# Operand dtypes of the one-hot table lookup: the hi/lo table halves, the one-hot mask, and the residual subtraction

A Trainium2 kernel in raw Bass, reviewed for correctness before it was run.

## The reference

~~~python
import numpy as np
import jax
import jax.numpy as jnp
def _softmax(x, axis=-1):
    return jax.nn.softmax(x, axis=axis)
def _gelu(x):
    return jax.nn.gelu(x, approximate=True)
def _silu(x):
    return jax.nn.silu(x)
def _sigmoid(x):
    return jax.nn.sigmoid(x)
def _layernorm(x, axis=-1, eps=1e-05):
    m = jnp.mean(x, axis=axis, keepdims=True)
    v = jnp.var(x, axis=axis, keepdims=True)
    return (x - m) / jnp.sqrt(v + eps)
def _scatter_add(tgt, idx, src, axis=0):
    return tgt.at[idx].add(src)
def _segment_sum(src, seg, n):
    return jax.ops.segment_sum(src, seg, n)
kernel_name = 'mk_dlrm_tower_d1_rec_r8_9a555a'
def setup_inputs(seed: int=0):
    np.random.seed(seed)
    _w = jnp.asarray
    def _rec_inputs():
        import jax
        import jax.numpy as jnp
        _tk = jax.random.key(seed)
        ids = jnp.stack([jax.random.randint(jax.random.fold_in(_tk, 200 + f), (512,), 0, v, jnp.int32) for f, v in enumerate([125000, 1000, 12500, 12500, 1250, 1000, 1250, 12500, 1000, 1000, 1000, 1250, 1000, 1000, 1000, 12500, 1000, 12500, 1250, 1000, 1250, 12500, 12500, 1250, 1250, 1000])], axis=1)
        tbl_0 = 0.05 * jax.random.normal(jax.random.fold_in(_tk, 500 + 0), (125000, 128), jnp.float32)
        tbl_1 = 0.05 * jax.random.normal(jax.random.fold_in(_tk, 500 + 1), (1000, 128), jnp.float32)
        tbl_2 = 0.05 * jax.random.normal(jax.random.fold_in(_tk, 500 + 2), (12500, 128), jnp.float32)
        tbl_3 = 0.05 * jax.random.normal(jax.random.fold_in(_tk, 500 + 3), (12500, 128), jnp.float32)
        tbl_4 = 0.05 * jax.random.normal(jax.random.fold_in(_tk, 500 + 4), (1250, 128), jnp.float32)
        tbl_5 = 0.05 * jax.random.normal(jax.random.fold_in(_tk, 500 + 5), (1000, 128), jnp.float32)
        tbl_6 = 0.05 * jax.random.normal(jax.random.fold_in(_tk, 500 + 6), (1250, 128), jnp.float32)
        tbl_7 = 0.05 * jax.random.normal(jax.random.fold_in(_tk, 500 + 7), (12500, 128), jnp.float32)
        tbl_8 = 0.05 * jax.random.normal(jax.random.fold_in(_tk, 500 + 8), (1000, 128), jnp.float32)
        tbl_9 = 0.05 * jax.random.normal(jax.random.fold_in(_tk, 500 + 9), (1000, 128), jnp.float32)
        tbl_10 = 0.05 * jax.random.normal(jax.random.fold_in(_tk, 500 + 10), (1000, 128), jnp.float32)
        tbl_11 = 0.05 * jax.random.normal(jax.random.fold_in(_tk, 500 + 11), (1250, 128), jnp.float32)
        tbl_12 = 0.05 * jax.random.normal(jax.random.fold_in(_tk, 500 + 12), (1000, 128), jnp.float32)
        tbl_13 = 0.05 * jax.random.normal(jax.random.fold_in(_tk, 500 + 13), (1000, 128), jnp.float32)
        tbl_14 = 0.05 * jax.random.normal(jax.random.fold_in(_tk, 500 + 14), (1000, 128), jnp.float32)
        tbl_15 = 0.05 * jax.random.normal(jax.random.fold_in(_tk, 500 + 15), (12500, 128), jnp.float32)
        tbl_16 = 0.05 * jax.random.normal(jax.random.fold_in(_tk, 500 + 16), (1000, 128), jnp.float32)
        tbl_17 = 0.05 * jax.random.normal(jax.random.fold_in(_tk, 500 + 17), (12500, 128), jnp.float32)
        tbl_18 = 0.05 * jax.random.normal(jax.random.fold_in(_tk, 500 + 18), (1250, 128), jnp.float32)
        tbl_19 = 0.05 * jax.random.normal(jax.random.fold_in(_tk, 500 + 19), (1000, 128), jnp.float32)
        tbl_20 = 0.05 * jax.random.normal(jax.random.fold_in(_tk, 500 + 20), (1250, 128), jnp.float32)
        tbl_21 = 0.05 * jax.random.normal(jax.random.fold_in(_tk, 500 + 21), (12500, 128), jnp.float32)
        tbl_22 = 0.05 * jax.random.normal(jax.random.fold_in(_tk, 500 + 22), (12500, 128), jnp.float32)
        tbl_23 = 0.05 * jax.random.normal(jax.random.fold_in(_tk, 500 + 23), (1250, 128), jnp.float32)
        tbl_24 = 0.05 * jax.random.normal(jax.random.fold_in(_tk, 500 + 24), (1250, 128), jnp.float32)
        tbl_25 = 0.05 * jax.random.normal(jax.random.fold_in(_tk, 500 + 25), (1000, 128), jnp.float32)
        _rk = jax.random.fold_in(_tk, 7)
        r_dense_x = -0.000514642 + 1.00011 * jax.random.normal(jax.random.fold_in(_rk, 101), (512, 128), jnp.float32)
        W_top1 = 0.0456912 * jax.random.normal(jax.random.fold_in(_tk, 801), (479, 512), jnp.float32)
        W_top2 = 0.0441942 * jax.random.normal(jax.random.fold_in(_tk, 802), (512, 256), jnp.float32)
        W_top3 = 0.0625 * jax.random.normal(jax.random.fold_in(_tk, 803), (256, 1), jnp.float32)
        b_top1 = jnp.zeros((512,), jnp.float32)
        b_top2 = jnp.zeros((256,), jnp.float32)
        return (r_dense_x, ids, tbl_0, tbl_1, tbl_2, tbl_3, tbl_4, tbl_5, tbl_6, tbl_7, tbl_8, tbl_9, tbl_10, tbl_11, tbl_12, tbl_13, tbl_14, tbl_15, tbl_16, tbl_17, tbl_18, tbl_19, tbl_20, tbl_21, tbl_22, tbl_23, tbl_24, tbl_25, W_top1, b_top1, W_top2, b_top2, W_top3)
    r_dense_x, ids, tbl_0, tbl_1, tbl_2, tbl_3, tbl_4, tbl_5, tbl_6, tbl_7, tbl_8, tbl_9, tbl_10, tbl_11, tbl_12, tbl_13, tbl_14, tbl_15, tbl_16, tbl_17, tbl_18, tbl_19, tbl_20, tbl_21, tbl_22, tbl_23, tbl_24, tbl_25, W_top1, b_top1, W_top2, b_top2, W_top3 = _rec_inputs()
    def _L0_rec_setup():
        import jax, jax.numpy as jnp
        import numpy as np
        F = 26
        D = 128
        B = 2048
        _TRIU_I, _TRIU_J = np.triu_indices(F + 1, k=1)
        _TRIU_I = jnp.asarray(_TRIU_I)
        _TRIU_J = jnp.asarray(_TRIU_J)
        key = jax.random.key(seed)
        k1, k2 = jax.random.split(key)
        sparse_x = jax.random.normal(k1, (B, F, D), dtype=jnp.float32)
        dense_x = jax.random.normal(k2, (B, D), dtype=jnp.float32)
        return {'sparse_x': sparse_x, 'dense_x': dense_x}
    _L0_rec_all = _L0_rec_setup()
    _L0_rec_in = {k: v for k, v in _L0_rec_all.items() if k in ()}
    del _L0_rec_all
    return {'r_dense_x': r_dense_x, 'ids': ids, 'tbl_0': tbl_0, 'tbl_1': tbl_1, 'tbl_2': tbl_2, 'tbl_3': tbl_3, 'tbl_4': tbl_4, 'tbl_5': tbl_5, 'tbl_6': tbl_6, 'tbl_7': tbl_7, 'tbl_8': tbl_8, 'tbl_9': tbl_9, 'tbl_10': tbl_10, 'tbl_11': tbl_11, 'tbl_12': tbl_12, 'tbl_13': tbl_13, 'tbl_14': tbl_14, 'tbl_15': tbl_15, 'tbl_16': tbl_16, 'tbl_17': tbl_17, 'tbl_18': tbl_18, 'tbl_19': tbl_19, 'tbl_20': tbl_20, 'tbl_21': tbl_21, 'tbl_22': tbl_22, 'tbl_23': tbl_23, 'tbl_24': tbl_24, 'tbl_25': tbl_25, 'W_top1': W_top1, 'b_top1': b_top1, 'W_top2': W_top2, 'b_top2': b_top2, 'W_top3': W_top3}
def reference(r_dense_x, ids, tbl_0, tbl_1, tbl_2, tbl_3, tbl_4, tbl_5, tbl_6, tbl_7, tbl_8, tbl_9, tbl_10, tbl_11, tbl_12, tbl_13, tbl_14, tbl_15, tbl_16, tbl_17, tbl_18, tbl_19, tbl_20, tbl_21, tbl_22, tbl_23, tbl_24, tbl_25, W_top1, b_top1, W_top2, b_top2, W_top3):
    import jax
    import jax.numpy as jnp
    def _L0_rec_ref(sparse_x, dense_x):
        import jax, jax.numpy as jnp
        import numpy as np
        F = 26
        D = 128
        B = 2048
        _TRIU_I, _TRIU_J = np.triu_indices(F + 1, k=1)
        _TRIU_I = jnp.asarray(_TRIU_I)
        _TRIU_J = jnp.asarray(_TRIU_J)
        combined = jnp.concatenate([sparse_x, dense_x[:, None, :]], axis=1)
        interact = jnp.einsum('bfd,bgd->bfg', combined, combined)
        return interact[:, _TRIU_I, _TRIU_J]
    e = jnp.stack([tbl_0[ids[:, 0]], tbl_1[ids[:, 1]], tbl_2[ids[:, 2]], tbl_3[ids[:, 3]], tbl_4[ids[:, 4]], tbl_5[ids[:, 5]], tbl_6[ids[:, 6]], tbl_7[ids[:, 7]], tbl_8[ids[:, 8]], tbl_9[ids[:, 9]], tbl_10[ids[:, 10]], tbl_11[ids[:, 11]], tbl_12[ids[:, 12]], tbl_13[ids[:, 13]], tbl_14[ids[:, 14]], tbl_15[ids[:, 15]], tbl_16[ids[:, 16]], tbl_17[ids[:, 17]], tbl_18[ids[:, 18]], tbl_19[ids[:, 19]], tbl_20[ids[:, 20]], tbl_21[ids[:, 21]], tbl_22[ids[:, 22]], tbl_23[ids[:, 23]], tbl_24[ids[:, 24]], tbl_25[ids[:, 25]]], axis=1)
    z = _L0_rec_ref(e, r_dense_x)
    z = z.reshape(z.shape[0], -1)
    h = jnp.concatenate([z, r_dense_x], axis=1)
    h = jnp.maximum(h @ W_top1 + b_top1, 0.0)
    h = jnp.maximum(h @ W_top2 + b_top2, 0.0)
    y = h @ W_top3
    return y
_drawn_inputs = setup_inputs
def setup_inputs(seed=0):
    import zlib
    import numpy as np
    out = dict(_drawn_inputs(seed))
    spreads = {'b_top1': (0.0, 0.1), 'b_top2': (0.0, 0.1)}
    factors = {}
    for name, (base, spread) in spreads.items():
        noise = np.random.default_rng([zlib.crc32(name.encode()), seed]).standard_normal(out[name].shape)
        drawn = base * np.exp(spread * noise) if base else spread * noise
        out[name] = jnp.asarray(drawn.astype(out[name].dtype))
    for name, factor in factors.items():
        out[name] = (out[name] * factor).astype(out[name].dtype)
    return out
~~~

## The kernel before

This version passed the check below.

~~~python
from contextlib import ExitStack
import concourse.bass as bass
from concourse import mybir
P = 128
B = 512
D = 128
NTAB = 26
F = NTAB + 1
DENSE = NTAB
PAIRS = F * (F - 1) // 2
N1, N2 = 512, 256
TILES = B // P
S = 32
SLOTS = P // S
BANK = 512
HALF = S // 2
C1, C2 = N1 // P, N2 // P
LOOKUP = [1, 5, 8, 9, 10, 12, 13, 14, 16, 19, 25]
NL = len(LOOKUP)
FULL = 9
LATER_T = 1
VOC = 1000
VC = 8
VK = VOC // VC
VM = VK // 16 * 16
VD = 3
ACHUNKS = [2, 3, 2, 2, 3] + [2] * (NL - 5)
ABEFORE = [sum(ACHUNKS[:_k]) for _k in range(NL + 1)]
AWAY = 3
RAW = 3
WARM = 8
LOC = VC // 2
ROWB = 3
RUN = 2
GATHER = [f for f in range(NTAB) if f not in LOOKUP] + LOOKUP[FULL:]
NGA = len(GATHER)
ORDER = GATHER + LOOKUP[:FULL] + [DENSE]
SLOT_OF = {f: n for n, f in enumerate(ORDER)}
GROUPS = [[4, 4, 4, 3, 2], [4, 4, 4, 3], [4, 4, 4, 3], [4, 4, 4, 2, 1]]
GROUP_AT = [(_t, _g, sum(GROUPS[_t][:_g]), _m) for _t in range(TILES) for _g, _m in enumerate(GROUPS[_t])]
FIRST = [sum(len(_g) for _g in GROUPS[:_t]) for _t in range(TILES + 1)]
GROUPS_AFTER = {2: [0], 3: [1], 4: [2], 5: [3], 6: [4], 7: [5], 8: [6, 7]}
def first_tile(k):
    return 0 if k < FULL else LATER_T
FI = F - 1
GSIZE = [3, 3, 3, 3, 3, 3, 4, 4]
GFROM = [sum(GSIZE[:_g]) for _g in range(len(GSIZE))]
GPITCH = [_a + _m for _a, _m in zip(GFROM, GSIZE)]
GAT = [sum(_m * _p for _m, _p in zip(GSIZE[:_g], GPITCH)) for _g in range(len(GSIZE) + 1)]
ZC = 3
ZK = GAT[-1] // ZC
assert ZK * ZC == GAT[-1] and ZK <= P and sum(GSIZE) == FI
AHALF = 5
JPART = [0, GFROM[2], GFROM[AHALF], FI]
def pair_rows():
    row = {(a, b): a * (2 * F - a - 1) // 2 + b - a - 1 for a in range(F) for b in range(a + 1, F)}
    out = [None] * (ZC * P)
    for g, size in enumerate(GSIZE):
        for m in range(size):
            j = GFROM[g] + m + 1
            for i in range(j):
                c, n = divmod(GAT[g] + m * GPITCH[g] + i, ZK)
                out[c * P + n] = row[tuple(sorted((ORDER[i], ORDER[j])))]
    return out
def build(nc, denseT_in, ids, ids_lookup, tables, W1, W2, b1, b2w3_in, y):
    fp32 = mybir.dt.float32
    fp32r = mybir.dt.float32r
    u32 = mybir.dt.uint32
    i32 = mybir.dt.int32
    i16 = mybir.dt.int16
    ALU = mybir.AluOpType
    ACT = mybir.ActivationFunctionType
    with ExitStack() as ctx:
        def sb(name, shape, dt=fp32):
            return ctx.enter_context(nc.sbuf_tensor(name, shape, dt))
        def ps(name, shape):
            return ctx.enter_context(nc.psum_tensor(name, shape, fp32))
        def sem(name):
            return ctx.enter_context(nc.semaphore(name))
        ids_sb = sb("ids_sb", [P, TILES, NTAB], i32)
        ids_bc = sb("ids_bc", [P, NL, B], i16)
        rows = sb("rows", [P, ROWB, NGA, D])
        ident = sb("ident", [P, P])
        ident_r = sb("ident_r", [P, P], fp32r)
        vnr_i = sb("vnr_i", [P, VC], i32)
        vnr = sb("vnr", [P, VC])
        ids_r = sb("ids_r", [P, TILES], fp32r)
        table_raw = sb("table_raw", [VK, RAW, VC, D])
        table_hi = sb("table_hi", [VK, 2, VC, D], fp32r)
        table_lo = sb("table_lo", [VK, 2, VC, D], fp32r)
        onehot = sb("onehot", [VK, 2, VC, B], fp32r)
        away = sb("away", [VK, 2, AWAY, B])
        featT = sb("featT", [P, TILES, P // RUN, F, RUN])
        denseT = sb("denseT", [P, TILES, P])
        gramT = sb("gramT", [P, FI, S])
        z = sb("z", [P, 2, GAT[-1]])
        zT = sb("zT", [P, ZC, 2, P])
        w1 = sb("w1", [P, ZC + 1, N1])
        w2 = sb("w2", [P, C1, N2])
        b1c = sb("b1c", [P, C1])
        b2w3 = sb("b2w3", [P, 2, N2])
        h1T = sb("h1T", [P, 2, C1, P])
        h2b = sb("h2b", [P, N2])
        h2w = sb("h2w", [P, N2])
        y_sb = sb("y_sb", [P, TILES])
        ps_tp = [ps(f"ps_tp{i}", [P, 4, P]) for i in range(2)]
        ps_gram = ps("ps_gram", [P, 2, BANK])
        ps_z = ps("ps_z", [P, BANK // P, P])
        ps_h1 = [ps(f"ps_h1{i}", [P, TILES, P]) for i in range(2)]
        ps_h2_bank = ps("ps_h2", [P, BANK])
        vnr_ps = ps_h1[1][0:VK, 0, 0:VC]
        last_z = [ps_tp[0][:, 0, :], ps_z[:, 1, :], ps_gram[:, 0, 0:P]]
        ps_h2 = [ps_h2_bank[:, 0:N2]] * (TILES - 1) + [ps_tp[1][:, 0:2, :].rearrange("p a b -> p (a b)")]
        first_bank = [ps_h1[0][:, :, :].rearrange("d t p -> d (t p)"), ps_h2_bank]
        later_bank = [ps_h2_bank, ps_h1[0][:, :, :].rearrange("d t p -> d (t p)")]
        table_bank = [ps_gram[:, k % 2, :] for k in range(FULL)] + later_bank
        ids_in = sem("ids_in")
        bc_in = [sem(f"bc_in_{k}") for k in range(1, NL)]
        ids_r_ready = sem("ids_r_ready")
        first_ids = sem("first_ids")
        dense_in = sem("dense_in")
        dense_used = sem("dense_used")
        w1_in = sem("w1_in")
        w2_in = sem("w2_in")
        small_in = sem("small_in")
        raw_in = [sem(f"raw_in_{i}") for i in range(RAW)]
        ident_zero = sem("ident_zero")
        ident_ready = sem("ident_ready")
        ident_r_ready = sem("ident_r_ready")
        vnr_ready = sem("vnr_ready")
        vnr_copied = sem("vnr_copied")
        rows_in = [[sem(f"rows_in_{t}_{g}") for g in range(len(GROUPS[t]))] for t in range(TILES)]
        hi_done = sem("hi_done")
        lo_done = sem("lo_done")
        onehot_dve = sem("onehot_dve")
        away_done = sem("away_done")
        warm_done = sem("warm_done")
        onehot_act = sem("onehot_act")
        table_done = sem("table_done")
        table_used = sem("table_used")
        group_done = sem("group_done")
        group_used = sem("group_used")
        gram_done = sem("gram_done")
        gramT_done = sem("gramT_done")
        z_done = sem("z_done")
        z_act = sem("z_act")
        ztp_done = sem("ztp_done")
        zT_done = sem("zT_done")
        ztp_last = sem("ztp_last")
        zT_act = sem("zT_act")
        zT_dve = sem("zT_dve")
        h1_done = sem("h1_done")
        h1_relu = sem("h1_relu")
        h2_done = sem("h2_done")
        h2_biased = sem("h2_biased")
        y_ready = sem("y_ready")
        y_out = sem("y_out")
        def square(g):
            return gramT[:, GFROM[g]:GFROM[g] + GSIZE[g], 0:GPITCH[g]]
        def packed(t, g):
            return z[:, t % 2, GAT[g]:GAT[g + 1]].rearrange("p (j i) -> p j i", i=GPITCH[g])
        def ids_ready(k, reader):
            return (first_ids, reader + 1) if k == 0 else (bc_in[k - 1], 16)
        def ids_of(k, reader):
            at = first_tile(k) * P
            return first_bank[reader][0:VK, :] if k == 0 else ids_bc[0:VK, k, at:B]
        block = ctx.enter_context(nc.Block())
        @block.sync
        def _(sp):
            def load_table(k):
                src = tables[LOOKUP[k]].rearrange("(k c) d -> k c d", c=VC)
                if k >= RAW:
                    sp.wait_ge(hi_done, k - RAW + 1)
                    sp.wait_ge(lo_done, 2 * (k - RAW + 1))
                sp.dma_start(table_raw[0:VM, k % RAW], src[0:VM]).then_inc(raw_in[k % RAW], 16)
                sp.dma_start(table_raw[VM:VK, k % RAW], src[VM:VK]).then_inc(raw_in[k % RAW], 16)
            def spread_ids(k):
                sp.dma_start(ids_bc[:, k, :], ids_lookup[:, k * B:(k + 1) * B].broadcast_to([P, B])).then_inc(bc_in[k - 1], 16)
            def load_w1(c):
                sp.dma_start(w1[:, c, :], W1[:, c, :]).then_inc(w1_in, 16)
            def load_w2(c):
                sp.dma_start(w2[:, 2 * c:2 * c + 2, :], W2[:, 2 * c:2 * c + 2, :]).then_inc(w2_in, 16)
            sp.dma_start(ids_sb[:, :, :], ids.rearrange("(p t) f -> p t f", t=TILES)).then_inc(ids_in, 16)
            load_table(0)
            spread_ids(1)
            load_table(1)
            spread_ids(2)
            load_table(2)
            spread_ids(3)
            load_table(3)
            spread_ids(4)
            for k in range(RAW + 1, NL):
                load_table(k)
                if k < NL - 1:
                    spread_ids(k + 1)
                if k == FULL - 2:
                    sp.dma_start(denseT[:, :, :], denseT_in.rearrange("d (t p) -> d t p", p=P)).then_inc(dense_in, 16)
            for c in range(ZC + 1):
                load_w1(c)
            sp.dma_start(b1c[:, :], b1).then_inc(small_in, 16)
            for c in range(C1 // 2):
                load_w2(c)
            sp.dma_start(b2w3[:, :, :].rearrange("p a n -> p (a n)"), b2w3_in.broadcast_to([P, 2 * N2])).then_inc(small_in, 16)
            sp.wait_ge(y_ready, TILES)
            with nc.allow_non_contiguous_dma(reason="four results of a sample row are 16 bytes"):
                sp.dma_start(y.rearrange("(p t) o -> p (t o)", t=TILES), y_sb[:, :]).then_inc(y_out, 16)
            sp.wait_ge(y_out, 16)
        @block.gpsimd
        def _(pool):
            nc.gpsimd.memset(ident[:, :], 0.0).then_inc(ident_zero, 1)
            nc.gpsimd.iota(vnr_i[:, :], pattern=[[1, VC]], base=0, channel_multiplier=VC).then_inc(vnr_ready, 1)
            pool.wait_ge(ident_zero, 1)
            nc.gpsimd.affine_select(out=ident[:, :], in_=ident[:, :], compare_op=ALU.not_equal, fill=1.0,
                                    base=0, pattern=[[-1, P]], channel_multiplier=1).then_inc(ident_ready, 1)
            pool.wait_ge(ids_in, 16)
            for t in range(TILES):
                if t >= ROWB:
                    pool.wait_ge(group_done, FIRST[t - ROWB + 1])
                for g, count in enumerate(GROUPS[t]):
                    at = sum(GROUPS[t][:g])
                    for n in range(at, at + count):
                        f = GATHER[n]
                        nc.gpsimd.indirect_dma_start(
                            out=rows[:, t % ROWB, n, :], out_offset=None, in_=tables[f],
                            in_offset=bass.IndirectOffsetOnAxis(ap=ids_sb[:, t, f:f + 1].bitcast(u32), axis=0),
                        ).then_inc(rows_in[t][g], 16)
        @block.tensor
        def _(pe):
            def keep_busy(count):
                for _ in range(count):
                    nc.tensor.matmul(ps_z[:, 0:ZC, :], ident_r[:, :],
                                     ident_r[:, :].rearrange("k (o p) -> k o p", o=1).broadcast_to([P, ZC, P]),
                                     start=True, stop=True)
            def broadcast_first_ids():
                pe.wait_ge(ids_r_ready, 1)
                for bank in first_bank:
                    for t in range(TILES):
                        last = nc.tensor.matmul(bank[:, t * P:(t + 1) * P], ids_r[:, t:t + 1].broadcast_to([P, P]),
                                                ident_r[:, :], start=True, stop=True)
                    last.then_inc(first_ids, 1)
            def lookup(k):
                if 2 <= k < FULL:
                    pe.wait_ge(table_used, k - 1)
                at = first_tile(k) * P
                pe.wait_ge(hi_done, k + 1)
                for n in range(2 * VC):
                    part, c = (n // VC, n % VC) if k == 0 else (n % 2, n // 2)
                    if c in (0, VD) and part == 0:
                        pe.wait_ge(onehot_dve, 2 * k + c // VD + 1)
                    if c >= VC - ACHUNKS[k] and part == 0:
                        pe.wait_ge(onehot_act, ABEFORE[k + 1] - VC + c + 1)
                    if c in (0, LOC) and part == 1:
                        pe.wait_ge(lo_done, 2 * k + c // LOC + 1)
                    last = nc.tensor.matmul(table_bank[k][:, at:B], (table_hi, table_lo)[part][:, k % 2, c, :],
                                            onehot[:, k % 2, c, at:B], start=n == 0, stop=n == 2 * VC - 1)
                last.then_inc(table_done, 1)
            def transpose_group(n):
                t, g, at, m = GROUP_AT[n]
                if n >= 2:
                    pe.wait_ge(group_used, n - 1)
                pe.wait_ge(rows_in[t][g], 16 * m)
                for k in range(m):
                    last = nc.tensor.transpose(ps_tp[n % 2][:, k, :], rows[:, t % ROWB, at + k, :], ident[:, :])
                last.then_inc(group_done, 1)
            def gram(t, bank):
                if bank == 0:
                    pe.wait_ge(group_used, FIRST[t + 1])
                    pe.wait_ge(table_used, FULL if t < LATER_T else NL)
                    pe.wait_ge(dense_used, 1)
                    if t >= 1:
                        pe.wait_ge(gramT_done, t)
                for k in range(HALF):
                    for s in range(SLOTS):
                        p = s * S + bank * HALF + k
                        last = nc.tensor.matmul(ps_gram[s * S:s * S + FI, bank, k * FI:(k + 1) * FI], featT[:, t, p // RUN, 0:FI, p % RUN],
                                                featT[:, t, p // RUN, 1:F, p % RUN], start=True, stop=True, tile_position=(0, s * S))
                last.then_inc(gram_done, 1)
            def transpose_z(t):
                pe.wait_ge(z_done, t + 1)
                if t >= 1:
                    pe.wait_ge(zT_done, t)
                for c in range(ZC):
                    last = nc.tensor.transpose(ps_z[0:ZK, c, :], z[:, t % 2, c * ZK:(c + 1) * ZK], ident[:, :])
                last.then_inc(ztp_done, 1)
            def transpose_last_z(c):
                t = TILES - 1
                if c == 0:
                    pe.wait_ge(z_act, AHALF)
                else:
                    pe.wait_ge(z_done, t + c)
                if c == 1:
                    pe.wait_ge(zT_done, t)
                nc.tensor.transpose(last_z[c][0:ZK], z[:, t % 2, c * ZK:(c + 1) * ZK], ident[:, :]).then_inc(ztp_last, 1)
            def layer1_dense(t, half):
                if t == 0:
                    pe.wait_ge(w1_in, 16 * (ZC + 1))
                    pe.wait_ge(table_used, NL)
                else:
                    pe.wait_ge(h1_relu, C1 * (t - 1) + C1 // 2 * (half + 1))
                for n in range(C1 // 2):
                    m = slice((half * C1 // 2 + n) * P, (half * C1 // 2 + n + 1) * P)
                    nc.tensor.matmul(ps_h1[half][:, n, :], w1[:, ZC, m], denseT[:, t, :], start=n == 0, stop=False)
            def layer1_pairs(t, half, c):
                for n in range(C1 // 2):
                    m = slice((half * C1 // 2 + n) * P, (half * C1 // 2 + n + 1) * P)
                    last = nc.tensor.matmul(ps_h1[half][:, n, :], w1[0:ZK, c, m], zT[0:ZK, c, t % 2, :],
                                            start=False, stop=n == C1 // 2 - 1 and c == ZC - 1)
                if c == ZC - 1:
                    last.then_inc(h1_done, 1)
            def dense(t):
                layer1_dense(t, 0)
                layer1_dense(t, 1)
            def pairs(t):
                pe.wait_ge(zT_done, t + 1)
                for half in range(2):
                    for c in range(ZC):
                        layer1_pairs(t, half, c)
            def layer2(t):
                if t == 0:
                    pe.wait_ge(w2_in, 16 * C1 // 2)
                elif t < TILES - 1:
                    pe.wait_ge(y_ready, t)
                for c in range(C1):
                    pe.wait_ge(h1_relu, C1 * t + c + 1)
                    last = nc.tensor.matmul(ps_h2[t], h1T[:, t % 2, c, :], w2[:, c, :],
                                            start=c == 0 and t < TILES - 1, stop=c == C1 - 1)
                last.then_inc(h2_done, 1)
            def bias_last():
                pe.wait_ge(group_used, FIRST[TILES])
                nc.tensor.matmul(ps_h2[TILES - 1], ident[:, :], b2w3[:, 0, :], start=True, stop=False)
            pe.wait_ge(ident_r_ready, 1)
            keep_busy(WARM // 2)
            broadcast_first_ids()
            keep_busy(WARM // 2)
            pe.wait_ge(ident_ready, 1)
            for k in range(FULL):
                lookup(k)
                for n in GROUPS_AFTER.get(k, []):
                    transpose_group(n)
            gram(0, 0)
            lookup(FULL)
            gram(0, 1)
            transpose_group(FIRST[2] - 1)
            lookup(FULL + 1)
            transpose_z(0)
            dense(0)
            pairs(0)
            gram(1, 0)
            layer2(0)
            gram(1, 1)
            dense(1)
            for n in range(FIRST[2], FIRST[3] - 1):
                transpose_group(n)
            transpose_z(1)
            transpose_group(FIRST[3] - 1)
            pairs(1)
            gram(2, 0)
            layer2(1)
            gram(2, 1)
            dense(2)
            transpose_group(FIRST[3])
            transpose_group(FIRST[3] + 1)
            transpose_z(2)
            transpose_group(FIRST[3] + 2)
            pe.wait_ge(zT_done, TILES - 1)
            for c in range(ZC):
                layer1_pairs(2, 0, c)
            transpose_group(FIRST[3] + 3)
            for c in range(ZC - 1):
                layer1_pairs(2, 1, c)
            transpose_group(FIRST[3] + 4)
            layer1_pairs(2, 1, ZC - 1)
            t = TILES - 1
            gram(t, 0)
            layer2(t - 1)
            gram(t, 1)
            dense(t)
            bias_last()
            for c in range(ZC):
                transpose_last_z(c)
                if c == 1:
                    pe.wait_ge(zT_act, 1)
                    layer1_pairs(t, 0, 0)
                    layer1_pairs(t, 1, 0)
            for c in range(1, ZC):
                pe.wait_ge(zT_dve, c)
                for half in range(2):
                    layer1_pairs(t, half, c)
            layer2(t)
        @block.scalar
        def _(act):
            def split_hi(k):
                act.wait_ge(raw_in[k % RAW], 32 * (k // RAW + 1))
                if k >= 2:
                    act.wait_ge(table_done, k - 1)
                nc.scalar.copy(table_hi[:, k % 2], table_raw[:, k % RAW]).then_inc(hi_done, 1)
            def write_away(k):
                act.wait_ge(*ids_ready(k, 1))
                if k >= 2:
                    act.wait_ge(onehot_act, ABEFORE[k - 1])
                at = first_tile(k) * P
                for a in range(ACHUNKS[k]):
                    c = VC - ACHUNKS[k] + a
                    nc.scalar.activation(away[:, k % 2, a, at:B], ids_of(k, 1), ACT.Abs,
                                         scale=-1.0, bias=vnr[0:VK, c:c + 1]).then_inc(away_done, 1)
            def write_onehot(k):
                if k >= 2:
                    act.wait_ge(table_done, k - 1)
                at = first_tile(k) * P
                for a in range(ACHUNKS[k]):
                    act.wait_ge(away_done, ABEFORE[k] + a + 1)
                    nc.scalar.activation(onehot[:, k % 2, VC - ACHUNKS[k] + a, at:B], away[:, k % 2, a, at:B], ACT.Relu,
                                         scale=-1.0, bias=1.0).then_inc(onehot_act, 1)
            def copy_table(k):
                t = first_tile(k)
                act.wait_ge(table_done, k + 1)
                nc.scalar.copy(featT[:, t:TILES, :, SLOT_OF[LOOKUP[k]], :].rearrange("d t p r -> d (t p) r"),
                               table_bank[k][:, t * P:B].rearrange("d (p r) -> d p r", r=RUN)).then_inc(table_used, 1)
            def copy_dense():
                act.wait_ge(dense_in, 16)
                nc.scalar.copy(featT[:, :, :, SLOT_OF[DENSE], :].rearrange("d t p r -> d (t p) r"),
                               denseT[:, :, :].rearrange("d t (p r) -> d (t p) r", r=RUN)).then_inc(dense_used, 1)
            def copy_group(n):
                t, g, at, m = GROUP_AT[n]
                act.wait_ge(group_done, n + 1)
                nc.scalar.copy(featT[:, t, :, at:at + m, :].rearrange("d p f r -> d f p r"),
                               ps_tp[n % 2][:, 0:m, :].rearrange("d f (p r) -> d f p r", r=RUN)).then_inc(group_used, 1)
            def relu1(t, half):
                if t == 0:
                    act.wait_ge(small_in, 32)
                act.wait_ge(h1_done, 2 * t + half + 1)
                for n in range(half * C1 // 2, (half + 1) * C1 // 2):
                    nc.scalar.activation(h1T[:, t % 2, n, :], ps_h1[n // 2][:, n % 2, :], ACT.Relu,
                                         bias=b1c[:, n:n + 1]).then_inc(h1_relu, 1)
            act.wait_ge(vnr_copied, 1)
            nc.scalar.activation(away[:, 0, 0, 0:VC], vnr[0:VK, :], ACT.Abs).then_inc(warm_done, 1)
            act.wait_ge(warm_done, 1)
            split_hi(0)
            write_away(0)
            write_onehot(0)
            write_away(1)
            split_hi(1)
            for k in range(1, FULL):
                write_onehot(k)
                if k == FULL - 1:
                    copy_dense()
                write_away(k + 1)
                split_hi(k + 1)
                copy_table(k - 1)
                for n in GROUPS_AFTER.get(k - 1, []):
                    copy_group(n)
            write_onehot(FULL)
            copy_table(FULL - 1)
            for n in GROUPS_AFTER[FULL - 1]:
                copy_group(n)
            write_away(FULL + 1)
            split_hi(FULL + 1)
            write_onehot(FULL + 1)
            copy_table(FULL)
            copy_group(FIRST[2] - 1)
            copy_table(FULL + 1)
            relu1(0, 0)
            relu1(0, 1)
            for n in range(FIRST[2], FIRST[3]):
                copy_group(n)
            relu1(1, 0)
            relu1(1, 1)
            for n in range(FIRST[3], FIRST[3] + 3):
                copy_group(n)
            relu1(2, 0)
            copy_group(FIRST[3] + 3)
            copy_group(FIRST[3] + 4)
            relu1(2, 1)
            t = TILES - 1
            act.wait_ge(ztp_done, t - 1)
            for g in range(AHALF):
                act.wait_ge(gramT_done, t + (1 if g < 2 else 2))
                nc.scalar.copy(packed(t, g), square(g)).then_inc(z_act, 1)
            act.wait_ge(ztp_last, 1)
            act.wait_ge(h1_done, 2 * (t - 1))
            nc.scalar.copy(zT[0:ZK, 0, t % 2, :], last_z[0][0:ZK]).then_inc(zT_act, 1)
            relu1(t, 0)
            relu1(t, 1)
        @block.vector
        def _(dve):
            def split_lo(k, c):
                dve.wait_ge(hi_done, k + 1)
                if k >= 2:
                    dve.wait_ge(table_done, k - 1)
                nc.vector.tensor_tensor(table_lo[:, k % 2, c:c + LOC], table_raw[:, k % RAW, c:c + LOC],
                                        table_hi[:, k % 2, c:c + LOC].bitcast(fp32), ALU.subtract).then_inc(lo_done, 1)
            def write_onehot(k, c):
                dve.wait_ge(*ids_ready(k, 0))
                if k >= 2:
                    dve.wait_ge(table_done, k - 1)
                at = first_tile(k) * P
                end = VD if c == 0 else VC - ACHUNKS[k]
                part = [VK, end - c, B - at]
                row = vnr[0:VK, c:end] if k == 0 else vnr_ps[:, c:end]
                nc.vector.tensor_tensor(
                    onehot[:, k % 2, c:end, at:B],
                    ids_of(k, 0).rearrange("k (o b) -> k o b", o=1).broadcast_to(part),
                    row.rearrange("k (c o) -> k c o", o=1).broadcast_to(part),
                    ALU.is_equal).then_inc(onehot_dve, 1)
            def table(k):
                write_onehot(k, 0)
                split_lo(k, 0)
                write_onehot(k, VD)
                split_lo(k, LOC)
            def transpose_gram(t, low=0, high=FI):
                dve.wait_ge(gram_done, 2 * (t + 1))
                if t >= 1:
                    dve.wait_ge(z_done, t)
                nc.vector.transpose(gramT[:, low:high, :],
                                    ps_gram[:, :, 0:HALF * FI].rearrange("p b (q j) -> p j b q", j=FI)[:, low:high]
                                    ).then_inc(gramT_done, 1)
            def pack_pairs(t, groups=range(len(GSIZE))):
                dve.wait_ge(gramT_done, t + (3 if t == TILES - 1 else 1))
                if t >= 2:
                    dve.wait_ge(ztp_done, t - 1)
                for g in groups:
                    last = nc.vector.tensor_copy(packed(t, g), square(g))
                last.then_inc(z_done, 1)
            def copy_zT(t):
                dve.wait_ge(ztp_done, t + 1)
                if t >= 2:
                    dve.wait_ge(h1_done, 2 * (t - 1))
                nc.vector.tensor_copy(zT[0:ZK, :, t % 2, :], ps_z[0:ZK, 0:ZC, :]).then_inc(zT_done, 1)
            def copy_last_zT(c):
                t = TILES - 1
                dve.wait_ge(ztp_last, c + 1)
                dve.wait_ge(h1_done, 2 * (t - 1))
                nc.vector.tensor_copy(zT[0:ZK, c, t % 2, :], last_z[c][0:ZK]).then_inc(zT_dve, 1)
            def finish(t):
                dve.wait_ge(h2_done, t + 1)
                if t == 0:
                    dve.wait_ge(small_in, 32)
                src = ps_h2[t]
                if t < TILES - 1:
                    if t >= 1:
                        dve.wait_ge(y_ready, t)
                    nc.vector.tensor_tensor(h2b[:, :], ps_h2[t], b2w3[:, 0, :], ALU.add).then_inc(h2_biased, 1)
                    dve.wait_ge(h2_biased, t + 1)
                    src = h2b[:, :]
                nc.vector.scalar_tensor_tensor(h2w[:, :], src, 0.0, b2w3[:, 1, :], op0=ALU.max, op1=ALU.mult,
                                               accum_out=y_sb[:, t:t + 1]).then_inc(y_ready, 1)
            dve.wait_ge(vnr_ready, 1)
            nc.vector.tensor_copy(vnr[:, :], vnr_i[:, :]).then_inc(vnr_copied, 1)
            nc.vector.tensor_copy(vnr_ps, vnr_i[0:VK, :]).then_inc(vnr_copied, 1)
            dve.wait_ge(ident_ready, 1)
            nc.vector.tensor_copy(ident_r[:, :], ident[:, :]).then_inc(ident_r_ready, 1)
            dve.wait_ge(ids_in, 16)
            nc.vector.tensor_copy(ids_r[:, :], ids_sb[:, :, LOOKUP[0]]).then_inc(ids_r_ready, 1)
            dve.wait_ge(vnr_copied, 2)
            write_onehot(0, 0)
            write_onehot(0, VD)
            split_lo(0, 0)
            split_lo(0, LOC)
            for k in range(1, NL):
                table(k)
            transpose_gram(0)
            pack_pairs(0)
            copy_zT(0)
            finish(0)
            transpose_gram(1)
            pack_pairs(1)
            copy_zT(1)
            finish(1)
            transpose_gram(2)
            pack_pairs(2)
            copy_zT(2)
            finish(2)
            for low, high in zip(JPART, JPART[1:]):
                transpose_gram(TILES - 1, low, high)
            pack_pairs(TILES - 1, range(AHALF, AHALF + 2))
            pack_pairs(TILES - 1, range(AHALF + 2, len(GSIZE)))
            copy_last_zT(1)
            copy_last_zT(2)
            finish(TILES - 1)
_INS = ["denseT", "ids", "ids_lookup"] + [f"tbl_{i}" for i in range(NTAB)] + ["W1", "W2", "b1", "b2w3"]
def kernel(**inputs):
    import numpy as _np
    import concourse.bacc as _bacc
    from concourse import mybir as _mybir
    from concourse.bass_utils import run_bass_kernel_spmd as _run
    a = {name: _np.ascontiguousarray(value) for name, value in inputs.items()}
    a["denseT"] = a["r_dense_x"].reshape(P, TILES, D).transpose(2, 1, 0).reshape(D, B)
    by_feature = a["ids"].reshape(P, TILES, NTAB).transpose(2, 1, 0)[_np.array(LOOKUP)]
    a["ids_lookup"] = _np.ascontiguousarray(by_feature).view(_np.int16).reshape(1, NL * B, 2)[:, :, 0]
    rows = pair_rows()
    w1 = _np.zeros(((ZC + 1) * P, N1), _np.float32)
    kept = _np.array([n for n, r in enumerate(rows) if r is not None])
    w1[kept] = a["W_top1"][_np.array([r for r in rows if r is not None])]
    w1[ZC * P:] = a["W_top1"][PAIRS:]
    a["W1"] = w1.reshape(ZC + 1, P, N1).transpose(1, 0, 2)
    a["W2"] = a["W_top2"].reshape(C1, P, N2).transpose(1, 0, 2)
    a["b1"] = a["b_top1"].reshape(C1, P).T
    a["b2w3"] = _np.concatenate([a["b_top2"], a["W_top3"][:, 0]]).reshape(1, 2 * N2)
    nc = _bacc.Bacc("TRN2", target_bir_lowering=False, num_devices=1)
    arrays, aps = {}, []
    for name in _INS:
        x = _np.ascontiguousarray(a[name])
        arrays[f"in_{name}"] = x
        aps.append(nc.dram_tensor(f"in_{name}", x.shape, _mybir.dt.from_np(x.dtype), kind="ExternalInput").ap())
    y = nc.dram_tensor("out_y", (B, 1), _mybir.dt.float32, kind="ExternalOutput").ap()
    build(nc, aps[0], aps[1], aps[2], aps[3:3 + NTAB], *aps[3 + NTAB:], y)
    r = _run(nc, [arrays], core_ids=[0])
    return r.results[0]["out_y"]
~~~

## The change

The lookup of the eleven small tables multiplies a split table (`table_hi`, `table_lo`) by a one-hot mask on TensorE. The change keeps the two table halves in plain fp32, so that no table value is rounded. It stores the mask in bfloat16, which holds 0 and 1 exactly and halves the mask's SBUF space from 32 KiB to 16 KiB per partition. The bitcast in `split_lo` goes away because `table_hi` already has the dtype that the subtraction wants.

~~~diff
--- before.py
+++ after.py
@@ -85,11 +85,11 @@
         vnr_i = sb("vnr_i", [P, VC], i32)
         vnr = sb("vnr", [P, VC])
         ids_r = sb("ids_r", [P, TILES], fp32r)
         table_raw = sb("table_raw", [VK, RAW, VC, D])
-        table_hi = sb("table_hi", [VK, 2, VC, D], fp32r)
-        table_lo = sb("table_lo", [VK, 2, VC, D], fp32r)
-        onehot = sb("onehot", [VK, 2, VC, B], fp32r)
+        table_hi = sb("table_hi", [VK, 2, VC, D], fp32)
+        table_lo = sb("table_lo", [VK, 2, VC, D], fp32)
+        onehot = sb("onehot", [VK, 2, VC, B], mybir.dt.bfloat16)
         away = sb("away", [VK, 2, AWAY, B])
         featT = sb("featT", [P, TILES, P // RUN, F, RUN])
         denseT = sb("denseT", [P, TILES, P])
         gramT = sb("gramT", [P, FI, S])
@@ -487,9 +487,9 @@
                 dve.wait_ge(hi_done, k + 1)
                 if k >= 2:
                     dve.wait_ge(table_done, k - 1)
                 nc.vector.tensor_tensor(table_lo[:, k % 2, c:c + LOC], table_raw[:, k % RAW, c:c + LOC],
-                                        table_hi[:, k % 2, c:c + LOC].bitcast(fp32), ALU.subtract).then_inc(lo_done, 1)
+                                        table_hi[:, k % 2, c:c + LOC], ALU.subtract).then_inc(lo_done, 1)
             def write_onehot(k, c):
                 dve.wait_ge(*ids_ready(k, 0))
                 if k >= 2:
                     dve.wait_ge(table_done, k - 1)
~~~

## The check

The check is the build for the chip, then a run in the instruction-level simulator with its race detector on. The run must end, and the outputs must be finite and agree with the reference within bounds. The ways it can end:

A. it passes
B. a data race: two accesses to the same memory (SBUF, PSUM or DRAM) that nothing orders, a PSUM bank conflict among them
C. a semaphore race: a wait that different increments can meet, or an increment or clear that is not ordered with a wait and can change what the wait sees
D. deadlock or hang: instructions wait on each other for ever, whether the build finds the cycle, the simulator stops, or the run times out
E. NaN or inf turns up in an output or on the way
F. wrong values: finite, but they differ from the reference by more than the check allows
G. a read of memory that was never written or still holds another tile's data, or an access out of bounds
H. the build refuses the kernel: no space, an operand or instruction that the hardware rules do not allow, or a check of the builder such as low-precision accumulation
I. the chip stops the program with an error

## The review, before the run

The diff touches three SBUF buffers and one operand of `split_lo`. No wait, increment, slot index or PSUM bank changes, so ordering is checked first and dtypes after.

**`table_hi`.** ACT writes it in `split_hi(k)`, after `raw_in` reaches `32 * (k // RAW + 1)` and, from k = 2, after `act.wait_ge(table_done, k - 1)`. PE reads it after `pe.wait_ge(hi_done, k + 1)`, and DVE reads it after the same count. The two slots, `k % 2`, are protected as before.

**`table_lo`.** DVE writes two halves per table, so `lo_done` ends at 22. PE waits for `2 * k + c // LOC + 1` at c = 0 and c = 4, which matches. The refill of `table_raw` waits for `hi_done` and `2 * (k - RAW + 1)` of `lo_done`, which is also unchanged.

**`onehot`.** DVE writes chunks 0 to 2, then 3 to `VC - ACHUNKS[k] - 1`, giving two increments per table. ACT writes the last `ACHUNKS[k]` chunks, and `sum(ACHUNKS)` is 24. PE's wait `ABEFORE[k + 1] - VC + c + 1` gives `ABEFORE[k + 1]` at c = 7, so every chunk is covered. Reuse of a slot waits for `table_done`.

**Duration.** A slower or faster lookup changes no order, because every handover goes through a semaphore. A new race or deadlock has no source in this diff.

**Space and alignment.** `onehot` shrinks from 2·8·512·4 = 32 KiB to 16 KiB per partition, and the table halves stay at 8 KiB each. The start at `at = 128` is byte 256 of a bf16 row, which is aligned. The narrower writes go to SBUF, so the PSUM rule on four-byte writes does not apply.

**Mask values.** `ALU.is_equal` and `Relu(1 - |id - v|)` give exactly 0 or 1 for integer ids below 1000. bf16 holds both values exactly. `away` stays fp32, so the distances are not rounded.

**The split.** With `table_hi` in fp32, `nc.scalar.copy(table_hi[:, k % 2], table_raw[:, k % RAW])` no longer rounds. `table_lo` then becomes exactly zero. The half of the 16 matmuls that reads `table_lo` adds nothing, which is wasted work but not a wrong value. The subtraction without the bitcast has fp32 on both sides and is legal.

**The matmul operands.** This is the place that deserves the least trust. `lookup` issues

`nc.tensor.matmul(table_bank[k][:, at:B], (table_hi, table_lo)[part][:, k % 2, c, :], onehot[:, k % 2, c, at:B], ...)`

Before the change both operands were fp32r. Now the stationary operand is four-byte fp32 and the moving operand is two-byte bf16, in one instruction.

Every other matmul keeps its two operands in one dtype: `ident_r` with `ident_r`, `ids_r` with `ident_r`, `w1` with `denseT` or `zT`, `h1T` with `w2`, `ident` with `b2w3`, and `featT` with itself. Nothing in the kernel shows that a mixed fp32 and bf16 pair is accepted.

The Trainium skill's TensorE page treats fp32 as a separate case on the weight path: fast weight load is on only for dtypes other than fp32. Fp32 also does not go through the separate weight load that narrower dtypes can use. A single matmul would then have to load its stationary side as fp32 and stream its moving side as bf16. That pairing is what an operand check in the builder would be expected to refuse.

Neither side is bitcast or converted at the call. The conflict is met at the first `lookup(0)`, while the program is being built, before any value or order can matter.

If the builder and simulator did accept the pair, the values would be right. The mask is exact, each sum has one non-zero term, and `table_hi` is the raw table. A pass is therefore the main alternative. A smaller one is that the fp32 side is read at reduced precision, with a zero `table_lo` no longer repairing it.

Chances: A 9%, B 1%, C 0.5%, D 0.5%, E 0.5%, F 3%, G 0.5%, H 84%, I 1%.

Forecast: H

## The result

The version was refused by the build.

~~~text
AssertionError: matmul: lhsT has dtype dt.float32 and rhs dt.bfloat16; when either input is float32 or float32r both must have the same dtype (the compiler back end fails NEFF generation with NCC_IBIR034 "Mixing of 32-bit and non-32-bit Matmult inputs not supported"); tensor_copy one operand into a tile of the other's dtype
  line 606, in kernel: build(nc, aps[0], aps[1], aps[2], aps[3:3 + NTAB], *aps[3 + NTAB:], y)
  line 227, in build: @block.tensor
  line 337, in _: lookup(k)
  line 254, in lookup: last = nc.tensor.matmul(table_bank[k][:, at:B], (table_hi, table_lo)[part][:, k % 2, c, :],
~~~

## Why

The fault is in three declarations read together. `table_hi` and `table_lo` went from `fp32r` to `fp32`, and `onehot` went from `fp32r` to `mybir.dt.bfloat16`. No single declaration is refused where it stands, but the buffers meet as operands of one matmul call in `lookup`, which takes a table half on one side and the mask on the other:

`nc.tensor.matmul(table_bank[k][:, at:B], (table_hi, table_lo)[part][:, k % 2, c, :],`
`onehot[:, k % 2, c, at:B], start=n == 0, stop=n == 2 * VC - 1)`

The stationary operand (lhsT) is now four-byte fp32 and the moving operand (rhs) is two-byte bf16. The builder's rule, as the message states it, is that "when either input is float32 or float32r both must have the same dtype". It names the pair as `dt.float32` and `dt.bfloat16`. Before the change both operands were fp32r, so the rule held.

The assertion fires while the tensor block is being built. The matmuls built ahead of it all use matching operands:

- `keep_busy(WARM // 2)` is called twice and builds 4 matmuls each time, on `ident_r` with `ident_r`.
- `broadcast_first_ids` builds 2 banks × 4 tiles = 8 matmuls, on `ids_r` with `ident_r`.

Next comes `for k in range(FULL): lookup(k)`. Its first trip is k = 0 with n = 0, which gives part 0 and c = 0, so lhsT is `table_hi[:, 0, 0, :]`. The traceback does not give k or n. Since the dtypes are the same on every trip, the first matmul that `lookup` builds is the one that fails. Semaphores, slots, banks and data values play no part, because nothing has been simulated yet.

No repair is shown. The smallest one that the message supports is to declare the mask as `onehot = sb("onehot", [VK, 2, VC, B], fp32)` (not run). Both operands are then fp32. Matmuls with two fp32 operands already appear in the version that passed, for instance `w1` with `denseT`. The mask returns to its earlier 32 KiB per partition, and the earlier layout fitted. This removes the cause itself, since the pair no longer mixes dtypes.

Two half measures would leave the rule broken. Setting only `onehot` back to `fp32r` pairs fp32 with fp32r. Setting only the two table halves back to `fp32r` pairs fp32r with bf16. Restoring all three declarations, and the `.bitcast(fp32)` with them, gives back the version that passed.

The edit in `split_lo` has nothing to do with this refusal. With `table_hi` in fp32 the bitcast had no work left, and the subtraction feeds the matmul only through `table_lo`. With fp32 halves `table_lo` should be exactly zero, so half of the lookup matmuls would add nothing. That is waste rather than a fault, and it was not run.

The evidence does not settle whether the rest of the change holds. `@block.scalar` and `@block.vector` come after the tensor block in the code, and the traceback ends inside the tensor block. Neither the bf16 writes of `onehot` nor the changed subtraction was therefore shown to be accepted. Nor is it known whether the smallest repair also meets the numeric bounds and the race detector.

## On a chip

No program would reach the chip: the message says that the compiler back end fails NEFF generation with NCC_IBIR034 for such a pair. What the hardware would do with a mixed pair is not shown. This rests on the tool message alone.

## The review in hindsight

The forecast was right, and so was the place. The step that decided it was to read the dtypes of both operands at the one call where the changed buffers meet: "the stationary operand is four-byte fp32 and the moving operand is two-byte bf16, in one instruction." The review then listed the kernel's other matmul pairs and found each of one dtype. It also placed the refusal at the first `lookup(0)`, during the build, which agrees with the traceback and the order of the code.

The one weak spot is the support offered for the rule. The fast weight load passage of the TensorE page concerns how weights are loaded and says nothing about mixed operands, so it does not establish a refusal. The review was inferring the rule from the absence of any mixed pair in the kernel and from the separate weight path of fp32, and its wording ("would be expected to refuse") shows that it was an inference.

## What to carry to other kernels

When a change alters the dtype of an SBUF buffer, find every matmul that reads it and write down the dtypes of both operands. If either is float32 or float32r, the builder demands the same dtype on the other side, even when the narrower type holds every value exactly. By the rule's wording, fp32 and fp32r also count as different dtypes, so the operands have to be changed together.
